# A change to a kernel

A Trainium2 kernel in raw Bass. Each change is traced through the code before it is run; then its result is given, and at the end why.

## The inputs

The reference program's inputs, by name, type and shape:

~~~text
L0_attn_x: float32 [2, 2048, 256]
L0_attn_ln_g: float32 [256]
L0_attn_ln_b: float32 [256]
L0_attn_W_in: float32 [256, 1024]
L0_attn_conv_w: float32 [512, 1, 4]
L0_attn_conv_b: float32 [512]
L0_attn_W_b: float32 [512, 16]
L0_attn_W_c: float32 [512, 16]
L0_attn_W_delta: float32 [512, 512]
L0_attn_b_delta: float32 [512]
L0_attn_log_A: float32 [512, 16]
L0_attn_Dp: float32 [512]
L0_attn_W_out: float32 [512, 256]
L0_ffn_rW1: float32 [256, 512]
L0_ffn_rb1: float32 [512]
L0_ffn_rW2: float32 [512, 4]
L0_ffn_rb2: float32 [4]
L0_ffn_We1: float32 [4, 256, 1024]
L0_ffn_be1: float32 [4, 1024]
L0_ffn_We2: float32 [4, 1024, 256]
L0_ffn_be2: float32 [4, 256]
L1_attn_Wq: float32 [256, 256]
L1_attn_bq: float32 [256]
L1_attn_Wk: float32 [256, 256]
L1_attn_bk: float32 [256]
L1_attn_Wv: float32 [256, 256]
L1_attn_bv: float32 [256]
L1_attn_Wo: float32 [256, 256]
L1_attn_bo: float32 [256]
L1_attn_Wqs: float32 [3, 16]
L1_attn_bqs: float32 [3]
L1_attn_Wks: float32 [3, 16]
L1_attn_bks: float32 [3]
L1_attn_Wvs: float32 [3, 16]
L1_attn_bvs: float32 [3]
L1_attn_temp: float32 []
L1_ffn_W1: float32 [256, 1024]
L1_ffn_b1: float32 [1024]
L1_ffn_W2: float32 [1024, 256]
L1_ffn_b2: float32 [256]
~~~

## The kernel

This version passes the check below. Parts that the changes do not touch are left out, as marked.

~~~python
from contextlib import ExitStack
import numpy as np
import concourse.bass as bass
from concourse import mybir
F32 = mybir.dt.float32
BF16 = mybir.dt.bfloat16
I32 = mybir.dt.int32
ALU = mybir.AluOpType
ACT = mybir.ActivationFunctionType
AX = mybir.AxisListType
P = 128
B, L, D = 2, 2048, 256
TOK = B * L
CH = 512
NCH = TOK // CH
CB = L // CH
TT = CH // P
# ... lines 18 to 20 left out
NS = 16
TAPS = 4
NE = 4
RB = 2 * D // P
HB = 4 * D // P
NH = 16
HD = D // NH
C3 = 3
# ... lines 29 to 34 stand in the diff
        engine.wait_ge(semaphore, value)
def wait_alone(engine, passed, semaphore, value):
    at_least(engine, semaphore, value)
    engine.sem_inc(passed, 1)
def layer_norm(nc, dve, steps, c, src, dst, tmp, passed):
    done = [0]
    def step(last, alone=False):
        last.then_inc(steps, 1)
        done[0] += 1
        if alone:
            wait_alone(dve, passed, steps, c * LN_STEPS + done[0])
        else:
            dve.wait_ge(steps, c * LN_STEPS + done[0])
    stats, mv, ve, half, seed, r, t = tmp
    n = src.shape[1]
    for i in range(n):
        last = nc.vector.bn_stats(stats[:, i, :], src[:, i, :])
    step(last, alone=True)
    for i in range(n):
        last = nc.vector.bn_aggr(mv[:, i, :], stats[:, i, :])
    step(last)
    step(nc.vector.tensor_scalar(ve, mv[:, :, 1], EPS, None, ALU.add))
    step(nc.vector.tensor_scalar(half, ve, -0.5, None, ALU.mult))
    step(nc.vector.tensor_scalar(seed, ve.bitcast(I32), 1, None, ALU.logical_shift_right))
    step(nc.vector.tensor_scalar(r.bitcast(I32), seed, -1.0, float(RSQRT_SEED), ALU.mult, ALU.add))
    for _ in range(3):
        step(nc.vector.tensor_tensor(t, r, r, ALU.mult))
        step(nc.vector.tensor_tensor(t, t, half, ALU.mult))
        step(nc.vector.scalar_tensor_tensor(r, t, 1.5, r, ALU.add, ALU.mult))
    for i in range(n):
        last = nc.vector.tensor_scalar(dst[:, i, :], src[:, i, :], mv[:, i, 0:1], r[:, i:i + 1],
# ... lines 66 to 71 stand in the diff
            sb(name + "_seed", [P, TT], I32)[:], sb(name + "_r", [P, TT])[:],
            sb(name + "_t", [P, TT])[:])
SLOT_OF_DOWN = [7, 8, 9, 10, 11, 12, 15, 16]
DOWN_BANK = [4, 5, 4, 5, 4, 4, 5, 4]
DOWN_AFTER = [None, None, 0, 1, 2, 4, 3, 5]
SLOT_OF_UP = [6, 7, 8, 9, 10, 11, 13, 14]
C_RING = 2
def mamba_moe_qkv(nc, a, scr, chunks=NCH):
    with ExitStack() as ctx:
        def sb(name, shape, dt=F32):
            return ctx.enter_context(nc.sbuf_tensor(name, shape, dt))
# ... lines 83 to 90 left out
        cols = sb("cols", [P, a["cols"].shape[1]])
        neg_a = sb("neg_a", [P, NS * DB])
        r_w1 = sb("r_w1", [P, KD, RB * P])
        r_w2 = sb("r_w2", [P, RB, NE])
        r_b2 = sb("r_b2", [P, NE])
        e_w1 = sb("e_w1", [P, 2, KD, HB * P])
        e_w2 = sb("e_w2", [P, 2, HB, D])
        e_b2 = sb("e_b2", [NE, D])
# ... lines 99 to 107 left out
        xn_tok = sb("xn_tok", [P, TT, D])
# ... lines 109 to 125 left out
        x1_tok = sb("x1_tok", [P, TT, D])
        x2_tok = sb("x2_tok", [P, TT, D])
        x1T = sb("x1T", [P, KD, CH])
        lg = sb("lg", [P, TT, NE])
        lmax = sb("lmax", [P, TT])
        lexp = sb("lexp", [P, TT, NE])
        prob = sb("prob", [P, TT, NE])
        beats = sb("beats", [P, NE, TT, NE])
        rank = sb("rank", [P, TT, NE])
        cw = sb("cw", [P, TT, NE])
# ... lines 136 to 141 stand in the diff
        q_f = sb("q_f", [P, KD, CH])
        k_f = sb("k_f", [P, KD, CH])
        bc_rest = q_f[0:6 * NS, 0, :]
        bc_mid = q_f[0:6 * NS, 1, :].bitcast(BF16)[:, 0:CH]
        cr = soft[0:CX, 0:2, :]
        kb_f = cr[0:NH, 1, :]
        xc = hid[0:CX, 4:6, :]
# ... lines 149 to 154 stand in the diff
            soft_ready delta_ready du_ready bc_steps b_mm c_stored decay_ready bx_ready h_ready state_kept
# ... lines 156 to 162 stand in the diff
        c_loaded = [sem(f"c_loaded{i}") for i in range(C_RING)]
        w1_loaded = [sem("w1_loaded0"), sem("w1_loaded1")]
        w2_loaded = [sem("w2_loaded0"), sem("w2_loaded1")]
        order = [("router", i) for i in range(RB)] + [("logits", 0)]
        order += [("up", 0, i) for i in range(HB)] + [("cwT", i) for i in range(2)]
        order += [("up", 1, i) for i in range(HB)] + [("base", i) for i in range(2)]
        order += [("up", e, i) for e in (2, 3) for i in range(HB)]
        for name, n in (("x2T", 2), ("vT", 2), ("v_tok", 2), ("q", 2), ("k", 2), ("cross", 4)):
# ... lines 171 to 195 left out
        def inside(c):
            return not isinstance(c, int) or 0 <= c < chunks
# ... lines 198 to 203 left out
        moe_rows = [(r_b2[:], a["r_b2"]),
                    (temp[:], a["temp"])]
        W_MAMBA = 16 * len(mamba_loads)
        W_MOE = 16 * (len(moe_loads) + len(moe_rows))
        @block.sync
        def _(sp):
            def load_x(c):
                at_least(sp, s["xn_turned"], c)
# ... lines 212 to 219 stand in the diff
                sp.dma_start(c_sb[:, n % C_RING, :], scr["c"][bass.ds(c * NS + n, 1), :].partition_broadcast(P))\
                    .then_inc(c_loaded[n % C_RING], 16)
            def store_c(c):
                sp.wait_ge(s["bc_copied"], c + 1)
                sp.dma_start(scr["c"][bass.ds(c * NS, NS), :], bc_f[NS:2 * NS, :]).then_inc(s["c_stored"], 16)
            def load_w1(c, e):
                if e >= 2:
                    wait_full(sp, c, ("up", e - 2, HB - 1))
                elif not isinstance(c, int) or c > 0:
                    wait_full(sp, c - 1, ("up", e + 2, HB - 1))
                sp.dma_start(e_w1[:, e % 2], a["e_w1"][:, e]).then_inc(w1_loaded[e % 2], 16)
            def load_w2(c, e):
                at_least(sp, s["down_mm"], c * 2 * NE + 2 * (e - 2) + 2)
# ... lines 233 to 239 stand in the diff
                tok = bass.ds(c * CH, CH)
                for pair in range(2):
                    wait_read(sp, c, ("v_tok", pair))
                    sp.sem_inc(s["passed_sp"], 1)
                sp.dma_start(scr["v"][tok, :].rearrange("(s p) n -> p s n", p=P), v_tok)\
                    .then_inc(s["v_stored"], 16)
            def store_parts(c, i, name):
                wait_alone(sp, s["passed_sp"], s["parts_steps"], c * 8 + 4 * i + 4)
                for m in range(KD):
                    rows = bass.ds((c // CB) * D + m * P, P)
                    sp.dma_start(scr[name][rows, bass.ds(c % CB, 1), :, :].rearrange("p o i t -> p (o i) t"),
                                 parts[:, :, m, :]).then_inc(s[name + "_stored"], 16)
            def store_kb(c):
                wait_alone(sp, s["passed_sp"], s["kb_steps"], c * 5 + 5)
                sp.dma_start(scr["kb"][bass.ds((c // CB) * NH, NH), bass.ds(c % CB, 1), :, :]
                             .rearrange("p o i t -> p (o i) t"), kb_parts[:]).then_inc(s["kb_stored"], 16)
# ... lines 256 to 267 stand in the diff
                        store_v(q)
                    if n == 7 and inside(i + 2):
                        load_x(i + 2)
                    if n == 8 and inside(q):
                        store_parts(q, 0, "q")
                    if n in (8, 10) and inside(m):
                        load_w1(m, 2 + (n - 8) // 2)
                    if n == 9 and inside(q):
# ... lines 276 to 286 left out
                    if n == 15 and inside(f):
                        wait_alone(sp, s["passed_sp"], s["c_stored"], 16 * (f + 1))
# ... lines 289 to 299 left out
            for t, src in moe_rows:
                sp.dma_start(t, src.partition_broadcast(P)).then_inc(s["w_moe"], 16)
# ... lines 302 to 306 left out
                sp.wait_ge(s[name + "_stored"], 16 * n * chunks)
        @block.tensor
        def _(pe):
            mm = nc.tensor.matmul
            def broadcast(c, n):
                if n == 0:
                    pe.wait_ge(s["bc_steps"], c * 5 + 5)
                at_least(pe, s["bx_ready"], 2 * (c * NS + n - 1))
# ... lines 315 to 321 stand in the diff
                        last = nc.tensor.transpose(ps[:, 4 + k, i * P:(i + 1) * P],
                                                   xn_tok[:, i, k * P:(k + 1) * P], ident[:])
                last.then_inc(s["xn_turned"], 1)
            def project_x(c, blocks):
                for e in blocks:
                    if e < 2:
                        pe.wait_ge(s["xnT_ready"], c * KD + KD)
                    else:
# ... lines 330 to 361 left out
            def project_out(c):
                pe.wait_ge(s["g_ready"], c + 1)
                at_least(pe, s["abs_ready"], (c + 2) * DB if not isinstance(c, int) or c + 2 <= chunks
                         else chunks * DB)
                at_least(pe, s["down_read"], c * 2 * NE)
                for i in (2, 3, 0, 1):
                    o = ps[:, 4 + i // 2, (i % 2) * D:(i % 2 + 1) * D]
                    for m in range(DB):
                        last = mm(o, g[:, m, i * P:(i + 1) * P], w_out[:, m, :],
# ... lines 371 to 377 stand in the diff
                                                   x1_tok[:, i, k * P:(k + 1) * P], ident[:])
                last.then_inc(s["x1_turned"], 1)
            def router(c):
                pe.wait_ge(s["x1T_ready"], c + 1)
                for i in range(RB):
                    wait_free(pe, c, ("router", i))
                    for k in range(KD):
# ... lines 385 to 389 left out
                for i in range(TT):
                    for k in range(RB):
                        last = mm(bank(("logits", 0))[:, i * NE:(i + 1) * NE],
# ... lines 393 to 395 left out
            def turn_weights(c):
                pe.wait_ge(s["router_steps"], c * 8 + 8)
                for j in range(2):
                    wait_free(pe, c, ("cwT", j))
                    for i in range(2):
                        last = nc.tensor.transpose(bank(("cwT", j))[0:NE, i * P:(i + 1) * P],
# ... lines 402 to 420 left out
            def down(c, e, pair):
# ... lines 422 to 429 left out
                if DOWN_AFTER[at] is not None:
                    pe.wait_ge(s["down_read"], c * 2 * NE + DOWN_AFTER[at] + 1)
# ... lines 432 to 434 left out
                for i in range(2):
                    for k in range(HB):
                        last = mm(ps[:, DOWN_BANK[at], i * D:(i + 1) * D],
                                  hid[:, k, (2 * pair + i) * P:(2 * pair + i + 1) * P],
                                  e_w2[:, e % 2, k, :], start=k == 0, stop=k == HB - 1)
                last.then_inc(s["down_mm"], 1)
            def project(c, key, w, rhs, rows=P):
                wait_free(pe, c, key)
                for k in range(KD):
                    last = mm(bank(key)[0:rows], w[:, k, :], rhs[:, k, :],
# ... lines 445 to 451 stand in the diff
                        last = nc.tensor.transpose(bank(("x2T", k))[:, i * P:(i + 1) * P],
                                                   x2_tok[:, i, k * P:(k + 1) * P], ident[:])
                    full(last, ("x2T", k))
            def project_v(c):
                wait_read(pe, c, ("x2T", 0))
                wait_read(pe, c, ("x2T", 1))
                for m in range(KD):
# ... lines 459 to 481 left out
            def add_keys(c, i):
# ... lines 483 to 489 left out
                at_least(pe, s["down_read"], (c + 1) * 2 * NE)
# ... lines 491 to 493 left out
            def key_bias(c, i):
                pe.wait_ge(s["kadd_read"], (c + 1) * KD)
                if inside(i - 1):
                    pe.wait_ge(s["down_read"], (i - 1) * 2 * NE + 1)
                pe.sem_inc(s["passed_pe"], 1)
                mm(ps[0:NH, 4, :], bqs[:], cr[:, 0, :], start=True, stop=True).then_inc(s["kb_mm"], 1)
            def iteration(i):
# ... lines 501 to 503 left out
                for n in range(NS):
                    if n == 0 and inside(q):
                        down(q, NE - 1, 1)
# ... lines 507 to 532 left out
                    if n == 12 and inside(f):
                        if inside(m):
                            pe.wait_ge(s["down_read"], m * 2 * NE + 4)
# ... lines 536 to 540 left out
                    if inside(m):
# ... lines 542 to 544 left out
                        for j in range(2 * NE):
# ... lines 546 to 553 left out
                    if n in (13, 14) and inside(f):
                        if n == 13 and inside(m):
                            pe.wait_ge(s["down_read"], m * 2 * NE + 6)
                        project_delta(f, 2 * (n - 13) + 1)
                    if n == 8 and inside(q):
                        key_bias(q, i)
                    if inside(i) and n + 2 < NS:
                        broadcast(i, n + 2)
# ... lines 562 to 568 stand in the diff
            fn = nc.scalar.activation
            def decays(c, n):
                for m in range(DB):
                    if n == 0 and m == 0:
                        act.wait_ge(s["delta_ready"], (c + 1) * 2)
                    at_least(act, s["h_ready"], (c * NS + n - 2) * DB + m + 1)
                    fn(decay[:, n % 2, m, :], delta[:, m, :], ACT.Exp,
                       scale=neg_a[:, n * DB + m:n * DB + m + 1]).then_inc(s["decay_ready"], 1)
            def y_begin(c):
                at_least(act, s["g_ready"], c)
                act.wait_ge(s["xb_ready"], (c + 1) * DB)
                for m in range(DB):
                    fn(y[:, m, :], xb[:, m, :], ACT.Copy, scale=col("d_skip", m)).then_inc(s["y_begun"], 1)
# ... lines 582 to 586 left out
            def copy_xn(c):
                act.wait_ge(s["xn_turned"], c + 1)
                at_least(act, s["z_mm"], c * DB)
                for k in range(KD):
                    fn(xnT[:, k, :], ps[:, 4 + k, :], ACT.Identity, scale=col("ln_g", k), bias=col("ln_b", k))\
                        .then_inc(s["xnT_ready"], 1)
            def copy_x(c, blocks):
# ... lines 594 to 596 left out
                for e in blocks:
                    act.wait_ge(s["xbr_mm"], c * DB + e + 1)
                    fn(x_br[:, e, TAPS - 1:], ps[:, 4 + e % 2, :], ACT.Copy).then_inc(s["xbr_copied"], 1)
                    fn(xb[:, e, :], ps[:, 4 + e % 2, :], ACT.Identity, scale=col("conv_w", (TAPS - 1) * DB + e),
# ... lines 601 to 610 left out
            def copy_delta(c, m):
# ... lines 612 to 616 left out
                src = ps[:, 5 - m % 2, :]
                fn(pre[:, m, :], src, ACT.Identity, bias=col("b_delta", m)).then_inc(s["pre_ready"], 1)
                fn(soft[:, m, :], src, ACT.Abs, bias=col("b_delta", m)).then_inc(s["abs_ready"], 1)
            def softplus(c):
                act.wait_ge(s["abs_ready"], (c + 1) * DB)
                for i in range(2):
                    half = slice(2 * i, 2 * i + 2)
                    fn(soft[:, half], soft[:, half], ACT.Exp, scale=-1.0).then_inc(s["soft_ready"], 1)
# ... lines 625 to 631 left out
            def gelu(c, key, dst, bias):
                wait_full(act, c, key)
                read(fn(dst, bank(key), ACT.Gelu, bias=bias), key)
# ... lines 635 to 641 left out
            def ups(c, e, half):
# ... lines 643 to 646 left out
                for i in range(4 * half, 4 * half + 4):
                    gelu(c, ("up", e, i), hid[:, i, :], col("e_b1", e * HB + i))
            def copy_v(c):
                at_least(act, s["down_mm"], (c + 1) * 2 * NE)
# ... lines 651 to 656 left out
            def copy_qk(c):
# ... lines 658 to 662 left out
                for j, (name, dst) in enumerate((("q", q_f), ("k", k_f))):
                    at_least(act, s["parts_steps"], 8 * c - 4 + 4 * j)
                    for m in range(KD):
                        wait_full(act, c, (name, m))
                        read(fn(dst[:, m, :], bank((name, m)), ACT.Identity,
                                bias=col("b" + name, m)), (name, m))
            def copy_cross(c):
                act.wait_ge(s["delta_ready"], 2 * (c + 3) if not isinstance(c, int) else 2 * min(c + 3, chunks))
                for i in range(4):
                    wait_full(act, c, ("cross", i))
                    dst = cr[:, i // 2, :] if i % 2 == 0 else xc[:, i // 2, :]
                    read(fn(dst, bank(("cross", i))[0:CX], ACT.Identity, bias=xcols[:, i:i + 1]), ("cross", i))
            def scale_bias(c):
                act.wait_ge(s["kb_mm"], c + 1)
                act.wait_ge(s["cross_steps"], c * 3 + 3)
                fn(kb_f, ps[0:NH, 4, :], ACT.Copy, scale=temp[0:NH, :]).then_inc(s["kb_scaled"], 1)
            def iteration(i):
# ... lines 680 to 682 left out
                for n in range(NS):
# ... lines 684 to 719 left out
                    if inside(m):
                        for j in range(2 * NE):
                            if n == SLOT_OF_UP[j]:
                                ups(m, j // 2, j % 2)
                    if n in (13, 14) and inside(f):
                        copy_delta(f, 2 * (n - 13) + 1)
                    if n == 8 and inside(q):
                        scale_bias(q)
                    if n == 15 and inside(f):
# ... lines 729 to 743 stand in the diff
                dve.wait_ge(s["delta_ready"], 2 * c)
                v.tensor_scalar(x_br[:, :, 0:TAPS - 1], x_br[:, :, CH:], keep, None, ALU.mult)\
                    .then_inc(s["halo_put"], 1)
            def conv(c, pair):
                for tap in range(TAPS - 1):
                    for j in range(2):
                        e = 2 * pair + j
                        if tap == 0:
# ... lines 752 to 757 left out
                        v.scalar_tensor_tensor(xb[:, e, :], x_br[:, e, tap:tap + CH], col("conv_w", tap * DB + e),
                                               xb[:, e, :], ALU.mult, ALU.add).then_inc(s["conv_steps"], 1)
            def split_bc(c):
# ... lines 761 to 766 left out
                v.tensor_tensor(bc_rest, bc_f[:], bc3[:], ALU.subtract).then_inc(steps, 1)
# ... lines 768 to 771 left out
                v.tensor_tensor(bc3[4 * NS:, :], bc_rest[4 * NS:, :], bc_mid[4 * NS:, :],
                                ALU.subtract).then_inc(steps, 1)
            def deltas(c):
                at_least(dve, s["decay_ready"], c * NS * DB)
                for i in range(2):
# ... lines 777 to 780 left out
                    v.scalar_tensor_tensor(delta[:, half], pre[:, half], 0.0, soft[:, half],
                                           ALU.max, ALU.add).then_inc(s["delta_ready"], 1)
                at_least(dve, s["bx_ready"], c * NS * 2)
                for i in range(2):
                    half = slice(2 * i, 2 * i + 2)
                    dve.wait_ge(s["delta_ready"], c * 2 + i + 1)
                    v.tensor_tensor(du[:, half], delta[:, half], xb[:, half], ALU.mult)\
                        .then_inc(s["du_ready"], 1)
            def b_times(c, n, half):
# ... lines 790 to 794 left out
                v.tensor_tensor(ps[:, 0:2, :], du[:, 2 * half:2 * half + 2],
                                ps[:, 2 + n % 2:3 + n % 2, :].to_broadcast([P, 2, CH]), ALU.mult)\
                    .then_inc(s["bx_ready"], 1)
            def scans(c, n, half):
                if half == 0:
                    at_least(dve, s["y_added"], c * NS + n - 1)
                for m in (2 * half, 2 * half + 1):
# ... lines 802 to 804 left out
                    v.tensor_tensor_scan(h[:, n % 2, m, :], decay[:, n % 2, m, :], ps[:, m % 2, :],
                                         state[:, n, m:m + 1], ALU.mult, ALU.add)\
                        .then_inc(s["h_ready"], 1)
            def keep_state(c, n):
                keep = cols[:, bass.ds(COL_AT["keep"] + c + 1, 1)]
                dve.wait_ge(s["h_ready"], (c * NS + n + 1) * DB)
                v.tensor_tensor(state[:, n, :], h[:, n % 2, :, CH - 1], keep.to_broadcast([P, DB]), ALU.mult)\
                    .then_inc(s["state_kept"], 1)
            def gated(c):
# ... lines 814 to 828 stand in the diff
                read(v.tensor_tensor(lg[:], bank(("logits", 0))[:, 0:TT * NE].rearrange("p (s e) -> p s e", e=NE),
                                     r_b2[:].unsqueeze(1).to_broadcast([P, TT, NE]), ALU.add), ("logits", 0))
                wait_read(dve, c, ("logits", 0))
                v.tensor_reduce(lmax[:], lg[:], AX.X, ALU.max).then_inc(steps, 1)
                dve.wait_ge(steps, c * 8 + 1)
                v.tensor_tensor(lg[:], lg[:], lmax[:].unsqueeze(2).to_broadcast([P, TT, NE]),
                                ALU.subtract).then_inc(steps, 1)
            def weigh(c):
                steps = s["router_steps"]
                dve.wait_ge(s["lexp_ready"], c + 1)
                v.tensor_reduce(lmax[:], lexp[:], AX.X, ALU.add).then_inc(steps, 1)
# ... lines 840 to 842 left out
                v.tensor_tensor(prob[:], lexp[:], lmax[:].unsqueeze(2).to_broadcast([P, TT, NE]),
                                ALU.mult).then_inc(steps, 1)
                dve.wait_ge(steps, c * 8 + 5)
                for j in range(NE):
                    for lo, hi, op in ((0, j, ALU.is_gt), (j + 1, NE, ALU.is_ge)):
                        if hi > lo:
                            last = v.tensor_tensor(beats[:, j, :, lo:hi],
# ... lines 850 to 853 left out
                v.tensor_reduce(rank[:], beats[:].rearrange("p j s e -> p s e j"), AX.X, ALU.add)\
                    .then_inc(steps, 1)
                dve.wait_ge(steps, c * 8 + 7)
                v.scalar_tensor_tensor(cw[:], rank[:], 2.0, prob[:], ALU.is_lt, ALU.mult)\
                    .then_inc(steps, 1)
            def turned_weights(c):
                for j in range(2):
                    wait_full(dve, c, ("cwT", j))
                    read(v.tensor_copy(cwT[:, 2 * j:2 * j + 2, :].rearrange("e s p -> e (s p)"),
                                       bank(("cwT", j))[0:NE, 0:2 * P]), ("cwT", j))
            def base(c):
                dve.wait_ge(s["down_read"], c * 2 * NE + 2)
                for j in range(2):
                    wait_full(dve, c, ("base", j))
                    rows = x1_tok[:, 2 * j:2 * j + 2, :].rearrange("p s n -> p (s n)")
                    read(v.tensor_tensor(rows, bank(("base", j)), rows, ALU.add), ("base", j))
            def down(c, e, pair):
                at = 2 * e + pair
                dve.wait_ge(s["down_mm"], c * 2 * NE + at + 1)
                if e == 0:
                    dve.wait_ge(s["x1_turned"], c + 1)
                elif e == 1:
                    wait_read(dve, c, ("base", pair))
                else:
                    dve.wait_ge(s["down_read"], c * 2 * NE + at - 1)
                for i in range(2):
                    t = 2 * pair + i
                    last = v.scalar_tensor_tensor(x1_tok[:, t, :], ps[:, DOWN_BANK[at], i * D:(i + 1) * D],
# ... lines 882 to 895 stand in the diff
                steps = s["cross_steps"]
                for i in range(2):
                    v.tensor_tensor(cr[:, i, :], cr[:, i, :], xc[:, i, :], ALU.mult).then_inc(steps, 1)
                dve.wait_ge(steps, c * 3 + 2)
                v.tensor_tensor(cr[:, 0, :], cr[:, 0, :], cr[:, 1, :], ALU.subtract).then_inc(steps, 1)
            def keys(c):
                for m in range(KD):
                    dve.wait_ge(s["kadd_mm"], c * KD + m + 1)
                    v.tensor_tensor(k_f[:, m, :], ps[:, 4 + m, :], k_f[:, m, :], ALU.add)\
                        .then_inc(s["kadd_read"], 1)
                for m in range(KD):
                    dve.wait_ge(s["kadd_read"], c * KD + m + 1)
                    v.tensor_scalar(k_f[:, m, :], k_f[:, m, :], temp[:, 0:1], None, ALU.mult)\
                        .then_inc(s["k_steps"], 1)
            def split_bias(c):
                dve.wait_ge(s["kb_scaled"], c + 1)
                at_least(dve, s["kb_stored"], 16 * c)
# ... lines 913 to 915 left out
                v.tensor_tensor(kb_f, kb_f, part[0], ALU.subtract).then_inc(steps, 1)
# ... lines 917 to 919 left out
                v.tensor_tensor(part[2], kb_f, part[1], ALU.subtract).then_inc(steps, 2)
            def iteration(i):
                f, m, q = i + 1, i - 1, i - 2
                if isinstance(i, int) and i == 1:
                    dve.wait_ge(s["w_moe"], W_MOE)
                for n in range(NS):
                    if inside(i):
                        b_times(i, n, 0)
# ... lines 928 to 933 stand in the diff
                        logits(m)
                    if n == 7 and inside(q):
                        keys(q)
                    if inside(m):
                        if n == 10:
                            base(m)
                        for j in range(6):
                            if n == SLOT_OF_DOWN[j] + 1:
                                down(m, j // 2, j % 2)
                        if n == 8:
                            turned_weights(m)
                    if inside(i):
                        b_times(i, n, 1)
                        scans(i, n, 1)
                        keep_state(i, n)
# ... lines 949 to 957 stand in the diff
                        weigh(m)
                    if n in (7, 9) and inside(f):
                        conv(f, (n - 7) // 2)
# ... lines 961 to 981 stand in the diff
            def times_c(c, n):
                pool.wait_ge(c_loaded[n % C_RING], 16 * (c * (NS // C_RING) + n // C_RING + 1))
                pool.wait_ge(s["h_ready"], (c * NS + n + 1) * DB)
                pool.wait_ge(s["state_kept"], c * NS + n + 1)
                for m in range(DB):
                    last = nc.gpsimd.tensor_tensor(h[:, n % 2, m, :], h[:, n % 2, m, :],
                                                   c_sb[:, n % C_RING, :], ALU.mult)
                last.then_inc(s["hc_ready"], 1)
            def add_y(c, n):
# ... lines 991 to 995 left out
                for m in range(DB):
                    last = nc.gpsimd.tensor_tensor(y[:, m, :], y[:, m, :], h[:, n % 2, m, :], ALU.add)
                last.then_inc(s["y_added"], 1)
            def split(c, i, src, part):
                steps, at = s["parts_steps"], c * 8 + 4 * i
                if part == 0:
                    if i == 0:
                        wait_read(pool, c, ("q", 0))
                        wait_read(pool, c, ("q", 1))
                        wait_alone(pool, s["passed_pool"], s["k_stored"], 32 * c)
                    else:
                        pool.wait_ge(s["k_steps"], KD * c + KD)
                        wait_alone(pool, s["passed_pool"], s["q_stored"], 32 * c + 32)
                    nc.gpsimd.tensor_copy(parts[:, 0], src).then_inc(steps, 1)
                elif part == 1:
                    pool.wait_ge(steps, at + 1)
                    nc.gpsimd.tensor_tensor(src, src, parts[:, 0], ALU.subtract).then_inc(steps, 1)
                elif part == 2:
                    wait_alone(pool, s["passed_pool"], steps, at + 2)
                    nc.gpsimd.tensor_copy(parts[:, 1], src).then_inc(steps, 1)
# ... lines 1016 to 1032 stand in the diff
KT = L // P
STEP = QC
PER_HEAD = KT * STEP
PAIR = 2
S_BANKS = 3
S_BANK = [i % S_BANKS for i in range(PER_HEAD - 4)] + [0, 1, 0, 1]
M_AT = 3
AV_BANK = 7
# ... lines 1041 to 1071 left out
def attention_ffn(nc, a, scr, out, heads=HEADS, chunks=NCH):
    batches, quads = heads // NH, NH // ROT
    with ExitStack() as ctx:
        def sb(name, shape, dt=F32):
            return ctx.enter_context(nc.sbuf_tensor(name, shape, dt))
# ... lines 1077 to 1103 left out
        hid = sb("hid_f", [P, HB, CH])
        ysum = sb("ysum", [P, TT, D])
        y = sb("y", [P, 2, TT, D])
        ln_tmp = ln_buffers(sb, "lnf")
        ps = ctx.enter_context(nc.psum_tensor("ps2", [P, 8, CH], F32))
        names = """loads v_loaded weights setup max_mm max_read max_ready neg_steps neg_stored
            v_staged scores_mm probs_ready av_mm av_copied inv_ready
            bias_added o_staged o_turned oT_ready wo_mm r_ready ln3_steps x3_turned x3T_ready
            x3b_ready up_mm hid_ready down_mm sum_ready ln4_steps y_stored
            passed_sp passed_dve passed_pool""".split()
# ... lines 1114 to 1120 left out
        def _(sp):
            def load_stack(u, j, slots):
                if slots is not None:
                    wait_alone(sp, s["passed_sp"], s["scores_mm"], slots)
                head = u & (HEADS - 1)
                rows = bass.ds(head * HD, HD)
                for i in range(6):
                    for dst, name, part in ((qs, "q", Q_PARTS[i]), (ks, "k", K_PARTS[i])):
                        sp.dma_start(dst[i * HD:(i + 1) * HD, j, :].rearrange("p (j t) -> p j t", t=CH),
                                     scr[name][rows, :, part, :]).then_inc(stack_loaded[j], 16)
                sp.dma_start(ks[STACK:K_MAX, j, :].rearrange("p (j t) -> p j t", t=CH),
                             scr["kb"][bass.ds(head, 1), :, :, :].rearrange("o j p t -> p (o j) t"))\
                    .then_inc(stack_loaded[j], 16)
            def load_neg(u, j):
# ... lines 1135 to 1137 left out
                wait_alone(sp, s["passed_sp"], s["neg_stored"], 16 * (u + 1))
# ... lines 1139 to 1157 left out
            def load_x2(c, j):
                sp.dma_start(xr[:, j], scr["x2"][bass.ds(c * CH, CH), :].rearrange("(s p) n -> p s n", p=P))\
                    .then_inc(x2_loaded[j], 16)
            def store_y(c):
                sp.wait_ge(s["ln4_steps"], (c + 1) * LN_STEPS)
                sp.dma_start(out[bass.ds(c * CH, CH), :].rearrange("(s p) n -> p s n", p=P), ysum[:])\
# ... lines 1164 to 1166 left out
            with sp.Fori(0, chunks // 2) as r:
                for j in range(2):
                    c = 2 * r + j
                    wait_alone(sp, s["passed_sp"], s["bias_added"], c + 1)
# ... lines 1171 to 1180 left out
        def _(pe):
# ... lines 1182 to 1278 left out
            def turn_x3(c):
                pe.wait_ge(s["ln3_steps"], (c + 1) * LN_STEPS)
# ... lines 1281 to 1293 left out
            def down(c):
                pe.wait_ge(s["hid_ready"], (c + 1) * HB)
                at_least(pe, s["sum_ready"], c)
                for i in range(TT):
                    for k in range(HB):
                        last = mm(ps[:, 6 + i // 2, (i % 2) * D:(i % 2 + 1) * D],
                                  hid[:, k, i * P:(i + 1) * P], w2[:, k, :],
                                  start=k == 0, stop=k == HB - 1)
                last.then_inc(s["down_mm"], 1)
# ... lines 1303 to 1317 left out
        def _(act):
# ... lines 1319 to 1348 left out
            def hidden(c):
                at_least(act, s["down_mm"], c)
                for i in range(HB):
                    act.wait_ge(s["up_mm"], c * HB + i + 1)
                    fn(hid[:, i, :], ps[:, i % 4, :], ACT.Relu, bias=b1[:, i:i + 1])\
# ... lines 1354 to 1362 left out
        def _(dve):
# ... lines 1364 to 1376 left out
            def negate(use, side, u):
                dve.wait_ge(s["max_mm"], use + 1)
                at_least(dve, s["neg_steps"], 3 * u)
                v.tensor_scalar(neg[:], ps[0:KT, slot(side), 0:P], -1.0, None, ALU.mult)\
# ... lines 1381 to 1385 left out
                v.tensor_tensor(neg_parts[:, 1, :], neg[:], neg_parts[:, 0, :], ALU.subtract)\
                    .then_inc(s["neg_steps"], 2)
            def normalise(use, side, u, h0):
# ... lines 1389 to 1393 left out
                v.tensor_tensor(o_all[:, bass.ds(b * KT, KT), bass.ds(hd * HD, HD)]
                                .rearrange("p (g t) n -> p t g n", t=TT),
                                o[:, :, :, 0:HD],
                                inv[:].unsqueeze(3).to_broadcast([P, TT, QC, HD]), ALU.mult)\
# ... lines 1398 to 1437 left out
            def stage_o(c, chunk):
                at_least(dve, s["o_turned"], c)
                v.tensor_copy(o_tok[:], o_all[:, bass.ds(chunk * TT, TT), :]).then_inc(s["o_staged"], 1)
            def norm3(c):
# ... lines 1442 to 1445 left out
                v.tensor_tensor(x3[:], ps[:, 4:6, :].rearrange("p a (s n) -> p (a s) n", n=D),
                                x3b[:], ALU.add).then_inc(s["r_ready"], 1)
                dve.wait_ge(s["r_ready"], c + 1)
                layer_norm(nc, dve, s["ln3_steps"], c, x3[:], x3[:], ln_tmp,
                           s["passed_dve"])
            def norm4(c):
                dve.wait_ge(s["down_mm"], c + 1)
                dve.wait_ge(s["x3b_ready"], c + 1)
                at_least(dve, s["y_stored"], 16 * c)
                v.tensor_tensor(ysum[:], ps[:, 6:8, :].rearrange("p a (s n) -> p (a s) n", n=D),
                                y[:, bass.ds(c & 1, 1)].rearrange("p o s n -> p (o s) n"), ALU.add)\
                    .then_inc(s["sum_ready"], 1)
                dve.wait_ge(s["sum_ready"], c + 1)
                layer_norm(nc, dve, s["ln4_steps"], c, ysum[:],
                           ysum[:], ln_tmp, s["passed_dve"])
# ... lines 1461 to 1469 left out
        def _(pool):
            def stage(u, b, hd, j):
                free = (u - ROT + 1) * KT
                wait_alone(pool, s["passed_pool"], s["av_mm"], free)
                column = bass.ds(hd * HD, HD)
                nc.gpsimd.tensor_copy(vh[:, j, :, 0:HD],
                                      v_all[:, bass.ds(b * KT, KT), bass.ds(hd * HD, HD)])\
# ... lines 1477 to 1490 left out
            with pool.Fori(0, chunks // 2) as r:
                for j in range(2):
                    c = 2 * r + j
                    pool.wait_ge(x2_loaded[j], 16 * (r + 1))
                    nc.gpsimd.tensor_tensor(x3b[:], xr[:, j], bo[:].unsqueeze(1).to_broadcast([P, TT, D]),
                                            ALU.add).then_inc(s["bias_added"], 1)
                    pool.wait_ge(s["ln3_steps"], (c + 1) * LN_STEPS)
                    nc.gpsimd.tensor_tensor(y[:, j], x3[:], b2[:].unsqueeze(1).to_broadcast([P, TT, D]),
                                            ALU.add).then_inc(s["x3b_ready"], 1)
COL_ORDER = [("ln_g", KD), ("ln_b", KD), ("conv_w", TAPS * DB), ("conv_b", DB), ("b_delta", DB),
             ("d_skip", DB), ("r_b1", RB), ("e_b1", NE * HB), ("bq", KD), ("bk", KD), ("bv", KD),
# ... lines 1502 to 1507 left out
def lay_out(i):
    def blocks(w):
        return np.ascontiguousarray(w.reshape(-1, P, w.shape[1]).transpose(1, 0, 2))
# ... lines 1511 to 1530 left out
    a["r_b2"] = i["L0_ffn_rb2"].reshape(1, NE)
# ... lines 1532 to 1561 left out
def kernel(**inputs):
# ... lines 1563 to 1567 left out
    a = {n[3:]: nc.dram_tensor(n, w.shape, mybir.dt.from_np(w.dtype), kind="ExternalInput").ap()
         for n, w in arrays.items()}
    out = nc.dram_tensor("out_y", [TOK, D], F32, kind="ExternalOutput").ap()
    scr = {n: nc.dram_tensor("scratch_" + n, shape, dt).ap() for n, (shape, dt) in SCRATCH.items()}
# ... lines 1572 to 1575 left out
~~~

## The check

Each version is built for the chip and then run in the instruction-level simulator with its race detector on. The run must end, and the outputs must be finite and agree with the reference within bounds. A version can fail by a data race, a semaphore race, a deadlock, NaN or inf, wrong values, a read of memory that it has not written, or a refusal by the build. The simulator fills memory that was never written with NaN and refuses most reads of bytes that still belong to an earlier tile.

## Change 1, to the kernel above

~~~diff
--- before.py
+++ after.py
@@ -29,6 +29,7 @@
 CX = C3 * NH
 EPS = 1e-5
 LN_STEPS = 16
+NORM_STEPS = 3
 RSQRT_SEED = 0x5F3759DF
 def at_least(engine, semaphore, value):
     if not (isinstance(value, int) and value <= 0):
@@ -66,6 +67,22 @@
                                        ALU.subtract, ALU.mult)
     step(last)
     assert done[0] == LN_STEPS
+def norm_stats(nc, dve, steps, c, src, tmp, passed):
+    stats, mv = tmp[0], tmp[1]
+    n = src.shape[1]
+    for i in range(n):
+        last = nc.vector.bn_stats(stats[:, i, :], src[:, i, :])
+    last.then_inc(steps, 1)
+    wait_alone(dve, passed, steps, c * NORM_STEPS + 1)
+    for i in range(n):
+        last = nc.vector.bn_aggr(mv[:, i, :], stats[:, i, :])
+    last.then_inc(steps, 1)
+def norm_apply(nc, steps, src, dst, tmp):
+    mv, r = tmp[1], tmp[5]
+    for i in range(src.shape[1]):
+        last = nc.vector.tensor_scalar(dst[:, i, :], src[:, i, :], mv[:, i, 0:1], r[:, i:i + 1],
+                                       ALU.subtract, ALU.mult)
+    last.then_inc(steps, 1)
 def ln_buffers(sb, name):
     return (sb(name + "_stats", [P, TT, 6])[:], sb(name + "_mv", [P, TT, 2])[:],
             sb(name + "_ve", [P, TT])[:], sb(name + "_half", [P, TT])[:],
@@ -136,6 +153,7 @@
         cwT = sb("cwT", [NE, TT, P])
         hid = sb("hid", [P, HB, CH])
         rh = hid[:, 0:RB, :]
+        residual = hid[:, 2:4, :].rearrange("p a (s n) -> p (a s) n", n=D)
         x2T = x1T
         vT = hid[:, 0:2, :]
         v_tok = hid[:, 6:8, :].rearrange("p a (s n) -> p (a s) n", n=D)
@@ -149,6 +167,7 @@
         parts = sb("parts", [P, 3, KD, CH], BF16)
         kb_parts = sb("kb_parts", [NH, 3, CH], BF16)
         ln_tmp = ln_buffers(sb, "ln")
+        powers = sb("powers", [P, 2, TT])
         ps = ctx.enter_context(nc.psum_tensor("ps1", [P, 8, CH], F32))
         names = """w_mamba w_moe setup_dve x_loaded residual_loaded ln0_steps xn_turned xnT_ready xbr_mm xbr_copied
             tap_ready conv_steps halo_put xb_ready z_mm gate_ready delta_mm bc_mm bc_copied pre_ready abs_ready
@@ -156,7 +175,7 @@
             hc_ready y_begun y_added g_ready out_mm r_ready ln1_steps x1_turned x1T_ready router_steps lexp_ready
             down_mm down_read ln2_steps k_steps cross_steps kadd_mm kadd_read kb_mm kb_scaled kb_steps
             parts_steps x2_stored v_stored
-            q_stored k_stored kb_stored neg_ready passed_sp passed_pe passed_dve passed_pool""".split()
+            q_stored k_stored kb_stored neg_ready powers_set ln0_scaled ln1_scaled ln2_scaled passed_sp passed_pe passed_dve passed_pool""".split()
         s = {n: sem(n) for n in names}
         side_full = [sem("side_full0"), sem("side_full1")]
         side_free = [sem("side_free0"), sem("side_free1")]
@@ -212,8 +231,8 @@
                 sp.dma_start(xn_tok[:], a["x"][bass.ds(c * CH, CH), :].rearrange("(s p) n -> p s n", p=P))\
                     .then_inc(s["x_loaded"], 16)
             def load_residual(c):
-                at_least(sp, s["ln2_steps"], c * LN_STEPS)
-                sp.dma_start(x1_tok[:], a["x"][bass.ds(c * CH, CH), :].rearrange("(s p) n -> p s n", p=P))\
+                at_least(sp, s["down_mm"], c * 2 * NE)
+                sp.dma_start(residual, a["x"][bass.ds(c * CH, CH), :].rearrange("(s p) n -> p s n", p=P))\
                     .then_inc(s["residual_loaded"], 16)
             def load_c(c, n):
                 at_least(sp, s["hc_ready"], c * NS + n - C_RING + 1)
@@ -233,7 +252,7 @@
                 sp.dma_start(e_w2[:, e % 2], a["e_w2"][:, e]).then_inc(w2_loaded[e % 2], 16)
             def store_x2(c):
                 tok = bass.ds(c * CH, CH)
-                sp.wait_ge(s["ln2_steps"], (c + 1) * LN_STEPS)
+                sp.wait_ge(s["ln2_steps"], (c + 1) * NORM_STEPS)
                 sp.dma_start(scr["x2"][tok, :].rearrange("(s p) n -> p s n", p=P), x2_tok[:])\
                     .then_inc(s["x2_stored"], 16)
             def store_v(c):
@@ -256,12 +275,12 @@
             def iteration(i):
                 f, m, q = i + 1, i - 1, i - 2
                 for n in range(NS):
+                    if n == 1 and inside(m):
+                        load_residual(m)
                     if inside(i) and n + 2 < NS:
                         load_c(i, n + 2)
                     if n == 1 and inside(m):
                         load_w2(m, 1)
-                    if n == 2 and inside(m):
-                        load_residual(m)
                     if n == 2 and inside(q):
                         store_x2(q)
                     if n == 4 and inside(q):
@@ -315,7 +334,7 @@
                 mm(ps[:, 2 + n % 2, :], sel[:, n:n + 1].to_broadcast([6 * NS, P]), bc3[:], start=True, stop=True)\
                     .then_inc(s["b_mm"], 1)
             def turn_xn(c):
-                pe.wait_ge(s["ln0_steps"], (c + 1) * LN_STEPS)
+                pe.wait_ge(s["ln0_steps"], (c + 1) * NORM_STEPS)
                 at_least(pe, s["gate_ready"], c * DB)
                 for k in range(KD):
                     for i in range(TT):
@@ -371,7 +390,7 @@
                                   start=m == 0, stop=m == DB - 1)
                 last.then_inc(s["out_mm"], 1)
             def turn_x1(c):
-                pe.wait_ge(s["ln1_steps"], (c + 1) * LN_STEPS)
+                pe.wait_ge(s["ln1_steps"], (c + 1) * NORM_STEPS)
                 for k in range(KD):
                     for i in range(TT):
                         last = nc.tensor.transpose(ps[:, 4 + k, i * P:(i + 1) * P],
@@ -445,7 +464,7 @@
                               start=k == 0, stop=k == KD - 1)
                 full(last, key)
             def turn_x2(c):
-                pe.wait_ge(s["ln2_steps"], (c + 1) * LN_STEPS)
+                pe.wait_ge(s["ln2_steps"], (c + 1) * NORM_STEPS)
                 for k in range(KD):
                     wait_free(pe, c, ("x2T", k))
                     for i in range(TT):
@@ -562,7 +581,7 @@
                     if inside(f) and n + 2 >= NS:
                         broadcast(f, n + 2 - NS)
             pe.wait_ge(s["w_mamba"], W_MAMBA)
-            pe.wait_ge(s["setup_dve"], 6)
+            pe.wait_ge(s["setup_dve"], 5)
             iterations(pe, iteration)
         @block.scalar
         def _(act):
@@ -729,15 +748,17 @@
                         softplus(f)
             act.wait_ge(s["w_mamba"], W_MAMBA)
             fn(neg_a[:], neg_a[:], ACT.Exp).then_inc(s["neg_ready"], 1)
-            act.wait_ge(s["setup_dve"], 6)
+            act.wait_ge(s["setup_dve"], 5)
             iterations(act, iteration)
         @block.vector
         def _(dve):
             v = nc.vector
-            def norm0(c):
+            def norm0_stats(c):
                 dve.wait_ge(s["x_loaded"], 16 * (c + 1))
-                layer_norm(nc, dve, s["ln0_steps"], c, xn_tok[:], xn_tok[:], ln_tmp,
-                           s["passed_dve"])
+                norm_stats(nc, dve, s["ln0_steps"], c, xn_tok[:], ln_tmp, s["passed_dve"])
+            def norm0_apply(c):
+                dve.wait_ge(s["ln0_scaled"], 2 * c + 2)
+                norm_apply(nc, s["ln0_steps"], xn_tok[:], xn_tok[:], ln_tmp)
             def halo(c):
                 keep = cols[:, bass.ds(COL_AT["keep"] + c, 1)]
                 dve.wait_ge(s["conv_steps"], c * (TAPS - 1) * DB)
@@ -814,15 +835,18 @@
                 dve.wait_ge(s["y_added"], (c + 1) * NS)
                 dve.wait_ge(s["gate_ready"], (c + 1) * DB)
                 v.tensor_tensor(g[:], y[:], gate[:], ALU.mult).then_inc(s["g_ready"], 1)
-            def norm1(c):
+            def norm1_stats(c):
+                at_least(dve, s["ln2_steps"], c * NORM_STEPS)
                 dve.wait_ge(s["out_mm"], c + 1)
                 dve.wait_ge(s["residual_loaded"], 16 * (c + 1))
-                v.scalar_tensor_tensor(x1_tok[:], x1_tok[:], 2.0,
+                v.scalar_tensor_tensor(x1_tok[:], residual, 2.0,
                                        ps[:, 4:6, :].rearrange("p a (s n) -> p (a s) n", n=D),
                                        ALU.mult, ALU.add).then_inc(s["r_ready"], 1)
                 dve.wait_ge(s["r_ready"], c + 1)
-                layer_norm(nc, dve, s["ln1_steps"], c, x1_tok[:], x1_tok[:], ln_tmp,
-                           s["passed_dve"])
+                norm_stats(nc, dve, s["ln1_steps"], c, x1_tok[:], ln_tmp, s["passed_dve"])
+            def norm1_apply(c):
+                dve.wait_ge(s["ln1_scaled"], 2 * c + 2)
+                norm_apply(nc, s["ln1_steps"], x1_tok[:], x1_tok[:], ln_tmp)
             def logits(c):
                 steps = s["router_steps"]
                 wait_full(dve, c, ("logits", 0))
@@ -882,14 +906,16 @@
                                                   cw[:, t, e:e + 1], x1_tok[:, t, :],
                                                   ALU.mult, ALU.add)
                 last.then_inc(s["down_read"], 1)
-            def norm2(c):
+            def norm2_stats(c):
                 dve.wait_ge(s["down_read"], (c + 1) * 2 * NE)
+                norm_stats(nc, dve, s["ln2_steps"], c, x1_tok[:], ln_tmp, s["passed_dve"])
+            def norm2_apply(c):
+                dve.wait_ge(s["ln2_scaled"], 2 * c + 2)
                 at_least(dve, s["x2_stored"], 16 * c)
                 if not isinstance(c, int) or c > 0:
                     for k in range(KD):
                         wait_full(dve, c - 1, ("x2T", k))
-                layer_norm(nc, dve, s["ln2_steps"], c, x1_tok[:], x2_tok[:], ln_tmp,
-                           s["passed_dve"])
+                norm_apply(nc, s["ln2_steps"], x1_tok[:], x2_tok[:], ln_tmp)
             def crossed(c):
                 for i in range(4):
                     wait_read(dve, c, ("cross", i))
@@ -928,6 +954,12 @@
                         scans(i, n, 0)
                     if n < 2 and inside(q):
                         down(q, NE - 1, n)
+                    if n == 1 and inside(q):
+                        norm2_stats(q)
+                    if n == 2 and inside(m):
+                        norm1_stats(m)
+                    if n == 12 and inside(i + 2):
+                        norm0_stats(i + 2)
                     if n == 5 and inside(q):
                         crossed(q)
                     if n == 6 and inside(m):
@@ -949,9 +981,9 @@
                     if n == 0 and inside(m):
                         gated(m)
                     if n == 1 and inside(q):
-                        norm2(q)
+                        norm2_apply(q)
                     if n == 2 and inside(m):
-                        norm1(m)
+                        norm1_apply(m)
                     if n == 3 and inside(f) and inside(i):
                         halo(f)
                     if n == 6 and inside(m):
@@ -961,21 +993,24 @@
                     if n == 9 and inside(q):
                         split_bias(q)
                     if n == 12 and inside(i + 2):
-                        norm0(i + 2)
+                        norm0_apply(i + 2)
                     if n == 13 and inside(f):
                         split_bc(f)
                     if n == 15 and inside(f):
                         deltas(f)
             v.memset(x_br[:, :, 0:TAPS - 1], 0.0).then_inc(s["halo_put"], 1)
             v.memset(state[:], 0.0).then_inc(s["setup_dve"], 1)
-            v.memset(beats[:], 0.0).then_inc(s["setup_dve"], 2)
+            v.memset(beats[:], 0.0).then_inc(s["setup_dve"], 1)
+            v.memset(powers[:, 0], EPS).then_inc(s["powers_set"], 1)
+            v.memset(powers[:, 1], -0.5).then_inc(s["powers_set"], 1)
             dve.wait_ge(s["w_mamba"], W_MAMBA)
             v.tensor_copy(sel[:], part_rows[:])\
                 .then_inc(s["setup_dve"], 2)
             dve.wait_ge(s["neg_ready"], 1)
             v.tensor_scalar(neg_a[:], neg_a[:], -1.0, None, ALU.mult).then_inc(s["setup_dve"], 1)
-            dve.wait_ge(s["setup_dve"], 6)
-            norm0(0)
+            dve.wait_ge(s["setup_dve"], 5)
+            norm0_stats(0)
+            norm0_apply(0)
             iterations(dve, iteration)
         @block.gpsimd
         def _(pool):
@@ -1016,17 +1051,33 @@
                 else:
                     pool.wait_ge(steps, at + 3)
                     nc.gpsimd.tensor_tensor(parts[:, 2], src, parts[:, 1], ALU.subtract).then_inc(steps, 1)
+            def scale(name, c):
+                pool.wait_ge(s[name + "_steps"], c * NORM_STEPS + 2)
+                nc.gpsimd.tensor_tensor(ln_tmp[2], ln_tmp[1][:, :, 1], powers[:, 0], ALU.add)\
+                    .then_inc(s[name + "_scaled"], 1)
+                pool.wait_ge(s[name + "_scaled"], c * 2 + 1)
+                nc.gpsimd.tensor_tensor(ln_tmp[5], ln_tmp[2], powers[:, 1], ALU.pow)\
+                    .then_inc(s[name + "_scaled"], 1)
             def iteration(i):
-                q = i - 2
+                m, q = i - 1, i - 2
                 for n in range(NS):
                     if inside(i):
                         times_c(i, n)
+                    if n == 0 and inside(q):
+                        scale("ln2", q)
+                    if n == 1 and inside(m):
+                        scale("ln1", m)
+                    if n == 11 and inside(i + 2):
+                        scale("ln0", i + 2)
+                    if inside(i):
                         add_y(i, n)
                     if 4 <= n < 8 and inside(q):
                         split(q, 0, q_f[:], n - 4)
                     if 9 <= n < 13 and inside(q):
                         split(q, 1, k_f[:], n - 9)
-            pool.wait_ge(s["setup_dve"], 6)
+            pool.wait_ge(s["powers_set"], 2)
+            scale("ln0", 0)
+            pool.wait_ge(s["setup_dve"], 5)
             iterations(pool, iteration)
 HEADS = B * NH
 QC = L // CH
~~~

### Trace

1. The diff, hunk by hunk.
 - `NORM_STEPS = 3`; new `norm_stats`, `norm_apply` on VectorE.
 - `residual` aliases `hid[:, 2:4]`; `powers` [P,2,TT] is new (32 bytes per partition).
 - Four semaphores: `powers_set`, `ln0_scaled`, `ln1_scaled`, `ln2_scaled`.
 - `load_residual` targets `residual`, waits on `down_mm`, and moves from SP slot 2 to the head of slot 1.
 - `store_x2`, `turn_xn`, `turn_x1`, `turn_x2` count by 3.
 - `setup_dve` goes from 6 to 5 on PE, ACT, DVE, Pool.
 - norm0, norm1, norm2 become a stats half in mid-slot and an apply half at slot end.
 - Pool gains `scale`: an add and a `pow` on `ln_tmp`, at n = 0, 1, 11 between `times_c` and `add_y`.

2. Setup counts. The increments are state 1, beats 1, `sel` 2, `neg_a` 1, total 5; every printed wait asks for 5. Pool first waits `powers_set` 2, raised by two memsets that DVE issues before any wait on Pool. `scale("ln0", 0)` then waits `ln0_steps` 2. DVE reaches `norm0_stats(0)` after its own setup, which needs ACT's `neg_ready` but nothing of Pool's. Startup closes.

3. Step counts. In chunk c, bn_stats brings steps to 3c+1, bn_aggr to 3c+2, apply to 3c+3. Pool waits `c * NORM_STEPS + 2`; consumers wait (c+1)*3. `scaled` goes to 2c+1, 2c+2; Pool waits the first, DVE the second. For c=0: 1, 2, 3 and 1, 2; for c=7: 22, 23, 24 and 15, 16. Each semaphore has one incrementing engine, whose next increment follows the preceding handshake. No wait can be met by a different increment.

4. Is `pow` legal on GpSimd? Operands are SBUF fp32 [P,4]: `ln_tmp[1][:, :, 1]` with step 2, `powers[:, 0]`, `powers[:, 1]`, `ln_tmp[2]`, `ln_tmp[5]`. No PSUM is involved, in line with the Trainium skill's PSUM page, which bars GpSimd from it. The skill does not say whether `tensor_tensor` takes `pow`; nothing printed rules it out, so this stays a residual risk. The arithmetic is (var + 1e-5)^-0.5, finite, the quantity that the removed iteration approximated. Pool's add-to-pow dependency has its own wait.

5. Are `mv`, `ve`, `r`, shared by three norms, overwritten early? The order is ln2(q) in slot 1, ln1(m) in slot 2, ln0(i+2) in slot 12.
 - ln2 to ln1: `at_least(dve, s["ln2_steps"], c * NORM_STEPS)` with c=m equals q's apply complete. Pool writes `r` only after `ln1_steps` 3m+2, hence after that wait.
 - ln1 to ln0: DVE's `logits(m)` in slot 6 waits the router result, behind `x1T_ready`, `x1_turned` and PE's wait for `ln1_steps` (m+1)*3.
 - ln0 to the next ln2: `norm0_apply` ends slot 12; `keep_state(i, 13)` waits `h_ready` of scans issued later on DVE. The skill's PSUM page calls VectorE's queue strict FIFO; the matmul-free loops in `layer_norm` likewise signal on their last instruction. FIFO issue alone is not completion, but slots 13 to 15 also pass through PE and Pool: Pool's `times_c(i, 13)` waits DVE's later increments, and DVE's scans in slot 15 wait `y_added`. At i=-1 and the startup pair, `conv(0)` depends on PE's `turn_xn(0)`, hence on `ln0_steps` 3, before `norm0_stats(1)`; the later `deltas(0)` waits its own later increments before any new norm.
 
6. Bytes of `residual`. `hid[:, 2:4]` is 1024 floats = TT*D. Earlier readers are the `down` matmuls of q; `at_least(sp, s["down_mm"], c * 2 * NE)` with c=m means all eight of q have completed. For m=0 nothing printed has used `hid`. During q's tail `vT` is 0:2, `xc` 4:6, `v_tok` 6:8: disjoint. Next writer is `rh` = 0:4 in m's router gelu. It waits the router matmul, which waits `x1T_ready`, which follows `turn_x1`, which waits `ln1_steps`, after DVE waited `r_ready`. The read precedes the overwrite.

7. `x1_tok` lost its DMA writer. The new writer is DVE's `scalar_tensor_tensor`, after `ln2_steps`. The old PE readers (`turn_x1(q)`) are covered by q's `down` with e==0, which waits `x1_turned`. `norm2_apply` keeps the `x2_stored` and `x2T` waits ahead of writing `x2_tok`.

8. Does the Pool/DVE handshake cycle at ln2? Pool: `times_c(i,0)`, `scale("ln2")`, `add_y(i,0)`. DVE slot 1: `scans(i,1,0)` needs `y_added` 16i+0, already met by the previous chunk; then down and stats, so Pool proceeds. DVE slot 2 needs 16i+1, raised by `add_y(i,0)` after the scale. At ln1: Pool passes `times_c(i,1)` once slot 1's `keep_state` is done; DVE slot 2 first half needs only `add_y(i,0)`. At ln0: slot 12 needs 16i+11, met by `add_y(i,10)`, and Pool then waits after `times_c(i,11)`. Slot 10's `split` sits behind q stores only, not behind slot 12. All three advance.

9. Moved waits and PE. `broadcast(i, n+2)` in PE slot n needs both `b_times` halves of slot n. `norm1_stats` now waits `out_mm` before `b_times(i,2,1)`. If `project_out(m)` sat in PE slot 3 or later, this would lock; the lines that place it are left out. Its printed needs (`g_ready` from slot 0, `down_read` from slot 1, `abs_ready` of chunk i) are met by DVE slot 1, so slot 1 or 2 is possible. `norm0_stats` waits `x_loaded`, issued at SP slot 7 behind `turn_xn(f)`, which `conv(f)` in DVE slot 7 already needs.

10. SP slot 1. `load_residual(m)` waits `down_mm` 8m before `load_c(i,3)`. PE raises that in slot 0, needing nothing from c row 3. `load_w2(m, 1)` evaluates to the same 8m. At i=8 and i=9 `load_c` is absent, and the norm calls pair up on both engines: ln2(6) with ln1(7), then ln2(7).

11. Weighing. No fault follows from the printed lines. The riskiest access is the DMA into `hid[:, 2:4]`, closed by the `down_mm` wait before it and the `ln1_steps` chain after it. Remaining doubts are the unseen slot of `project_out` and the operator `pow` on GpSimd. The forecast is that the version passes.

Verdict before the run: it passes the check (chance of passing: 79 in 100).

### Result

The version passed the check. It also gave the right result on a Trainium2 chip.

## Why change 1 passed

A near version failed with a data race:

~~~text
RaceCondition: Single-core race (core 0)
WRITE(x1_tok) without proper synchronization with prior op READ(x1_tok) which is DVE instruction #1658, but this WRITE is only synchronized with DVE instructions through #1657.
Prior Instruction I-9520 : DVE TensorScalarPtr wait:S[side_full0]>=162 out=[dt.float32@x2_tok_set:[[1024, 128], [1, 256]]] in=[dt.float32@x1_tok_set:[[1024, 128], [1, 256]], dt.float32@ln_mv_set:[[8, 128], [1, 1]], dt.float32@ln_r_set:[[4, 128], [1, 1]]] op0=AluOpType.subtract reverse0=False op1=AluOpType.mult reverse1=False apply_transpose=False is_tensor_scalar_addr=False is_scalar_tensor_tensor=False is_tensor_tensor_scan=False negate_second_output=False 
[cut]
~~~

From that version to this one:

~~~diff
--- before.py
+++ after.py
@@ -837,4 +837,5 @@
                 v.tensor_tensor(g[:], y[:], gate[:], ALU.mult).then_inc(s["g_ready"], 1)
             def norm1_stats(c):
+                at_least(dve, s["ln2_steps"], c * NORM_STEPS)
                 dve.wait_ge(s["out_mm"], c + 1)
                 dve.wait_ge(s["residual_loaded"], 16 * (c + 1))
~~~

The easiest place to break is `x1_tok` between `norm2_apply(q)` and `norm1_stats(m)`, both on VectorE, with q = m - 1. `norm2_apply` reads `x1_tok` into `x2_tok`; one slot later `v.scalar_tensor_tensor(x1_tok[:], residual, 2.0, ...)` overwrites it. In the starting kernel, the DMA into `x1_tok` sat between them: `at_least(sp, s["ln2_steps"], c * LN_STEPS)`, then DVE's wait on `residual_loaded`. The change sends that DMA to `residual` behind `down_mm`, which says nothing of the norm's reads. The new `at_least(dve, s["ln2_steps"], c * NORM_STEPS)` replaces the chain: with c = m it asks for 3m, reached only when q's apply signals.

The near version lacks just that line. Its message names a READ of `x1_tok` by a DVE TensorScalarPtr that writes `x2_tok` from `ln_mv` and `ln_r`, which is `norm_apply` for ln2. The unsynchronized WRITE is not identified; likely it is that `scalar_tensor_tensor`. It is ordered through #1657 but not #1658. With the one-line repair, the message shows the deciding rule: the checker wants a wait even between two DVE instructions in queue order. What the near version does on a chip is not run.

The trace in hindsight. The forecast was right. Step 7 decided it, with "after `ln2_steps`", though it did not name `norm2_apply`'s read of `x1_tok`; step 5 quoted the line and read it as q's apply complete. Step 11 put the greatest risk at the DMA into `hid[:, 2:4]`; the near version's fault was at `x1_tok`.

Step 8 is false in "Slot 10's `split` sits behind q stores only": slot 10 is part 1, which waits `pool.wait_ge(steps, at + 1)`. The store wait is in slot 9's part 0, with `k_steps` 2q+2 from DVE slot 7. The conclusion stands.

Step 9 left `project_out`'s slot open because its line is left out, and step 4 left `pow` on GpSimd open. The simulator pass settles the first for the build, and the build and the chip result settle the second.

To carry over. When a DMA load into a buffer is redirected and a compute instruction becomes that buffer's first writer, list the waits the DMA carried and check that a wait or an explicit drain still orders the new writer after the last reader's completion, even when both are on VectorE.
